# A change to a kernel

A Trainium2 kernel in Tile. Each change is traced through the code before it is run; then its result is given, and at the end why.

## The inputs

The reference program's inputs, by name, type and shape:

~~~text
L0_attn_x: float32 [8, 256, 128]
L0_attn_W_q: float32 [128, 128]
L0_attn_W_k: float32 [128, 128]
L0_attn_W_v: float32 [128, 128]
L0_ffn_Wr1: float32 [128, 64]
L0_ffn_br1: float32 [64]
L0_ffn_ln_scale: float32 [64]
L0_ffn_ln_bias: float32 [64]
L0_ffn_Wr2: float32 [64, 8]
L0_ffn_br2: float32 [8]
L0_ffn_W1: float32 [8, 128, 1024]
L0_ffn_b1: float32 [8, 1024]
L0_ffn_W2: float32 [8, 512, 128]
L0_ffn_b2: float32 [8, 128]
L1_attn_conv1_w: float32 [512, 1, 5]
L1_attn_conv1_b: float32 [512]
L1_attn_conv2_w: float32 [128, 4, 5]
L1_attn_conv2_b: float32 [128]
L1_attn_ln0_g: float32 [128]
L1_attn_ln0_b: float32 [128]
L1_attn_Wq: float32 [4, 128, 128]
L1_attn_bq: float32 [4, 128]
L1_attn_Wk: float32 [4, 128, 128]
L1_attn_bk: float32 [4, 128]
L1_attn_Wv: float32 [4, 128, 128]
L1_attn_bv: float32 [4, 128]
L1_attn_lnA_g: float32 [4, 128]
L1_attn_lnA_b: float32 [4, 128]
L1_attn_W1: float32 [128, 512]
L1_attn_b1: float32 [512]
L1_attn_W2: float32 [512, 128]
L1_attn_b2: float32 [128]
L1_attn_ln2_g: float32 [128]
L1_attn_ln2_b: float32 [128]
L1_ffn_w1_w: float32 [512, 128]
L1_ffn_w1_s: float32 [512]
L1_ffn_w2_w: float32 [512, 128]
L1_ffn_w2_s: float32 [512]
L1_ffn_h1_w: float32 [512, 512]
L1_ffn_h1_s: float32 [512]
L1_ffn_h2_w: float32 [512, 512]
L1_ffn_h2_s: float32 [512]
L1_ffn_w3_w: float32 [128, 512]
L1_ffn_w3_s: float32 [128]
~~~

## The kernel

This version passes the check below. Parts that the changes do not touch are left out, as marked.

~~~python
from contextlib import ExitStack
import numpy as np
import concourse.bass as bass
import concourse.tile as tile
from concourse import mybir
from concourse._compat import with_exitstack
from concourse.masks import make_identity
F32 = mybir.dt.float32
I32 = mybir.dt.int32
F16 = mybir.dt.float16
AF = mybir.ActivationFunctionType
ALU = mybir.AluOpType
AX = mybir.AxisListType
PSUM = bass.MemoryType.PSUM
P = 128
B, N, D = 8, 256, 128
T = B * N
NB = 4
TB = T // NB
NT = TB // P
BB = TB // N
E, F = 8, 512
FC = F // P
R = 64
L, NH = 4, 16
HD = D // NH
J, KW = 4, 5
PADN = N + KW - 1
CG = 32
NG = D // CG
SHIFT = 0.21
K = 2
NTT = T // P
UNITS = (K * T + E * (P - 1)) // P
SLOTS = UNITS * P
PAIRS, ODD = 16, 7
assert 2 * PAIRS + ODD == UNITS and ODD == E - 1
_singles = [(2 * PAIRS + i, 1) for i in range(ODD)]
_pairs = [(2 * i, 2) for i in range(PAIRS)]
TILES = _singles[:1] + sum((_pairs[3 * i : 3 * i + 3] + _singles[i + 1 : i + 2] for i in range(4)), [])
TILES += _pairs[12:] + _singles[5:]
NX = len(TILES)
AHEAD = 5
WP = {"w1": (0, 2 * F), "w2": (2 * F, 2 * F + FC * D)}
WP["b1"] = (WP["w2"][1], WP["w2"][1] + 2 * FC)
WP["b2"] = (WP["b1"][1], WP["b1"][1] + D)
WPACK = WP["b2"][1]
HALVES = np.concatenate([np.arange(0, D, 2), np.arange(1, D, 2)])
_COLS = [
    ("conv1_b", NG), ("conv2_b", 1),
    ("bq", L), ("bk", L), ("ln0_g", 1), ("ln0_b", 1), ("lnA_g", L), ("lnA_b", L), ("fb1", FC), ("fb2", 1), ("w1_s", FC), ("w2_s", FC), ("h1_s", FC), ("h2_s", FC), ("w3_s", 1),
]
_ROWS = [
    ("bv", L * D), ("ln2_g", D), ("ln2_b", D),
]
_TABS = [
    ("cosT", N), ("sinT", N), ("cos", NT * D), ("ssin", NT * D), ("heads", D), ("head", NH),
]
_MARKS = [
    ("rev", E), ("before", P), ("tile", 2), ("spare", UNITS), ("later", E * NTT), ("later2", 2 * E), ("full", E * T // P),
]
def _offsets(spec):
    at, found = 0, {}
    for name, n in spec:
        found[name] = (at, at + n)
        at += n
    return found, at
COLS, N_COLS = _offsets(_COLS)
ROWS, N_ROWS = _offsets(_ROWS)
TABS, N_TABS = _offsets(_TABS)
MARKS, N_MARKS = _offsets(_MARKS)
def _tables():
    inv = np.float32(1.0) / np.float32(10000.0) ** (np.arange(0, D, 2, dtype=np.float32) / np.float32(D))
    freqs = np.repeat(np.arange(N, dtype=np.float32)[:, None] * inv[None, :], 2, axis=-1).astype(np.float32)
    cos, sin = np.cos(freqs)[:, HALVES], np.sin(freqs)[:, HALVES]
    ssin = sin * np.where(np.arange(D) < D // 2, -1.0, 1.0).astype(np.float32)
    head = (HALVES[:, None] // HD == np.arange(NH)[None, :]).astype(np.float32)
    heads = np.repeat(head, HD, axis=1) / np.float32(N)
    def every(a):
        return np.tile(np.asarray(a, np.float32), (P, 1))
    def by_token(a):
        return np.tile(a.reshape(N // P, P, D).transpose(1, 0, 2).reshape(P, -1), (1, BB))
    parts = {
        "cosT": cos.T, "sinT": ssin.T, "cos": by_token(cos), "ssin": by_token(ssin), "heads": heads,
        "head": head / np.float32(N),
    }
    marks = {
        "rev": every(np.arange(E, 0, -1)),
        "before": np.triu(np.ones((P, P)), 1),
        "tile": np.pad(np.array([(u // 2, UNITS - u - n) for u, n in TILES]), ((0, P - NX), (0, 0))),
        "spare": K * T + np.arange(SLOTS).reshape(-1, P).T,
        "later": every(np.tile(np.arange(NTT) > 0, E)), "later2": every(np.tile(np.arange(E) > 0, 2)),
        "full": every(np.concatenate([np.tile(np.arange(h, T // P, 2) * P / N, E) for h in (1, 0)])),
    }
    tabs = np.concatenate([parts[n] for n, _ in _TABS], axis=1).astype(np.float32)
    marks = np.concatenate([marks[n] for n, _ in _MARKS], axis=1).astype(np.float32)
    token = [s * (np.arange(NTT)[None, :] * P + np.arange(P)[:, None] + 1) for s in (1, -1)]
    counts = np.concatenate([every(np.repeat(np.arange(P), K * NTT))] + token, axis=1).astype(np.float16)
    return {"tabs": tabs, "marks": marks, "counts": counts}
class Steps:
    HOP = {"PE": 170}
    def __init__(self, rings, look=0):
        self.rings = rings
        self.look = look
        self.steps, self.writers, self.users, self.tiles = [], {}, {}, {}
    def add(self, engine, cost, run, reads=(), writes=(), new=None, lag=0, bias=0, behind=()):
        i = len(self.steps)
        needs = {w for name in (*reads, *writes, *behind) for w in self.writers.get(name, ())}
        for name in {*reads, *writes}:
            self.users.setdefault(name, []).append(i)
        for name in writes:
            self.writers.setdefault(name, []).append(i)
        self.steps.append((engine, cost, run, needs, new or {}, lag, bias))
    def order(self):
        n = len(self.steps)
        rank, ahead, end = [0.0] * n, [[] for _ in range(n)], [None] * n
        for i, (_, _, _, needs, _, _, _) in enumerate(self.steps):
            for d in needs:
                ahead[d].append(i)
        for i in range(n - 1, -1, -1):
            engine, cost, _, _, _, lag, bias = self.steps[i]
            rank[i] = cost + lag + max((rank[j] for j in ahead[i]), default=0)
        missing = [len(s[3]) for s in self.steps]
        left = {name: len(u) for name, u in self.users.items()}
        over, free = {}, {}
        held = {ring: [None] * len(tiles) for ring, tiles in self.rings.items()}
        self.place = {}
        def since(name):
            return 0 if name is None else float("inf") if left[name] else over[name]
        ready, found = [i for i in range(n) if not missing[i]], []
        while ready:
            starts = {}
            for i in ready:
# ... lines 134 to 138 left out
                for ring in set(new.values()):
                    t = max(t, sorted(map(since, held[ring]))[list(new.values()).count(ring) - 1])
                if t < float("inf"):
                    starts.setdefault(engine, []).append((t, i))
            if not starts:
                raise AssertionError([(self.steps[i][0], self.steps[i][4], {r: [(n, left[n]) for n in held[r]] for r in self.steps[i][4].values()}) for i in ready])
            first = min(min(s)[0] for s in starts.values())
            t, i = max(
                ((t, i) for s in starts.values() if min(s)[0] == first for t, i in s if t <= first + self.look),
                key=lambda x: rank[x[1]] + self.steps[x[1]][6],
            )
# ... lines 150 to 153 left out
            for name, ring in new.items():
                had = held[ring]
                at = min(range(len(had)), key=lambda k: since(had[k]))
                had[at], self.place[name] = name, at
            for name in [name for name, u in self.users.items() if i in u]:
                left[name] -= 1
                over[name] = max(over.get(name, 0), end[i])
            for j in ahead[i]:
                missing[j] -= 1
                if not missing[j]:
                    ready.append(j)
        assert len(found) == n
        self.ends = end
        return found
    def trace(self):
        for i in self.order():
            _, _, run, _, new, _, _ = self.steps[i]
            for name, ring in new.items():
                self.tiles[name] = self.rings[ring][self.place[name]]
            run()
@with_exitstack
def tile_network(ctx: ExitStack, tc: tile.TileContext, a: dict, out: bass.AP):
    nc = tc.nc
    const = ctx.enter_context(tc.tile_pool(name="const", bufs=1))
    stream = ctx.enter_context(tc.tile_pool(name="stream", bufs=12))
    feat = ctx.enter_context(tc.tile_pool(name="feat", bufs=7))
    hidp = ctx.enter_context(tc.tile_pool(name="hid", bufs=5))
    small = ctx.enter_context(tc.tile_pool(name="small", bufs=6))
    psp = ctx.enter_context(tc.tile_pool(name="ps", bufs=8, space=PSUM))
    first = ctx.enter_context(ExitStack())
    once = first.enter_context(tc.tile_pool(name="once", bufs=1))
    expp = first.enter_context(tc.tile_pool(name="experts", bufs=4))
    dram = ctx.enter_context(tc.tile_pool(name="dram", bufs=1, space=bass.MemoryType.DRAM))
    tmpp = first.enter_context(tc.tile_pool(name="tmp", bufs=10))
    def res():
        return stream.tile([P, NT, D], F32, tag="res", name="res")
    def featT():
        return feat.tile([P, TB], F32, tag="featT", name="featT")
    def hidden():
        return hidp.tile([P, J * BB * PADN], F32, tag="hid", name="hid")
    def tmp():
        return tmpp.tile([P, TB], F32, tag="tmp", name="tmp")
    def ps():
        return psp.tile([P, TB], F32, tag="ps", name="ps")
    def by_tile(ap, n=NT):
        return ap.rearrange("p (i d) -> p i d", i=n)
    def load(shape, src, tag, pool=const):
        t = pool.tile(shape, F32, tag=tag, name=tag)
        nc.sync.dma_start(out=t, in_=src)
        return t
    ident = const.tile([P, P], F32, tag="ident", name="ident")
    make_identity(nc, ident)
    ones = const.tile([P, P], F32, tag="ones", name="ones")
    nc.gpsimd.memset(ones, 1.0 / N)
    shifts = const.tile([P, P], F32, tag="shifts", name="shifts")
    nc.gpsimd.memset(shifts, SHIFT)
    tiny = const.tile([P, 1], F32, tag="tiny", name="tiny")
    nc.gpsimd.memset(tiny, 1e-6)
    minus_half = const.tile([P, NT], F32, tag="minus_half", name="minus_half")
    nc.gpsimd.memset(minus_half, -0.5)
    def soon(shape, src, tag, pool=once):
        t = pool.tile(shape, F32, tag=tag, name=tag)
        nc.scalar.dma_start(out=t, in_=src)
        return t
    wqkv = soon([P, 3 * D], a["wqkv"], "wqkv")
    xTs, xs = [], []
    for blk in range(NB):
        xT = featT()
        nc.sync.dma_start(out=xT, in_=a["xT"][:, blk * TB : (blk + 1) * TB])
        xTs.append(xT)
    wr1 = soon([P, R], a["Wr1"], "wr1")
    biases = soon([P, R + E], a["biases"].partition_broadcast(P), "biases")
    wr2 = soon([2 * R, 2 * E], a["Wr2"], "wr2")
    lnr = soon([2 * R, 2], a["lnr"], "lnr")
    for blk in range(NB):
        x = res()
        nc.sync.dma_start(
            out=x, in_=a["x"][blk * TB : (blk + 1) * TB, :].rearrange("(i p) d -> p i d", p=P)
        )
        xs.append(x)
    marks = load([P, N_MARKS], a["marks"], "marks", once)
    counts = once.tile([P, (P + 1) * K * NTT], F16, tag="counts", name="counts")
    nc.sync.dma_start(out=counts, in_=a["counts"])
    cols = load([P, N_COLS], a["cols"], "cols")
    rows = load([P, N_ROWS], a["rows"].partition_broadcast(P), "rows")
# ... lines 239 to 242 left out
    fw1 = load([P, F], a["fW1"], "fw1")
    fw2 = load([P, FC, D], a["fW2"].rearrange("(c p) d -> p c d", p=P), "fw2")
    g1 = load([P, F], a["w1T"], "g1")
    g2 = load([P, F], a["w2T"], "g2")
    gh1 = load([P, FC, F], a["h1T"].rearrange("(c p) o -> p c o", p=P), "gh1")
    gh2 = load([P, FC, F], a["h2T"].rearrange("(c p) o -> p c o", p=P), "gh2")
    g3 = load([P, FC, D], a["w3T"].rearrange("(c p) o -> p c o", p=P), "g3")
    def col(name, i=0):
        at = COLS[name][0] + i
        return cols[:, at : at + 1]
    def row(name, i=0, n=None):
        at, end = ROWS[name]
        n = n or end - at
        return rows[:, at + i * n : at + (i + 1) * n]
    def tab(name):
        return tabs[:, TABS[name][0] : TABS[name][1]]
    def mark(name):
        return marks[:, MARKS[name][0] : MARKS[name][1]]
    taps1 = load([P, KW, J * CG], a["taps1"].rearrange("p (k m) -> p k m", k=KW), "taps1")
    taps2 = load([P, NG, KW, CG], a["taps2"].rearrange("p (g k c) -> p g k c", g=NG, k=KW), "taps2")
    def root(src, n, op, scalar):
        r = small.tile([P, n], F32, tag="root", name="root", bufs=12)
        nc.gpsimd.tensor_scalar(r, src, scalar, None, op)
        nc.gpsimd.tensor_tensor(r, r, minus_half[:, :n], ALU.pow)
        return r
    def moments(src):
        mv = small.tile([P, NT, 2], F32, tag="mv", name="mv")
        stats = small.tile([P, NT, 6], F32, tag="stats", name="stats")
        for i in range(NT):
            nc.vector.bn_stats(stats[:, i, :], src[:, i, :])
        for i in range(NT):
            nc.vector.bn_aggr(mv[:, i, :], stats[:, i, :])
        return mv
    def dense(w, src, n_in=1):
        p = ps()
        for c in range(n_in):
            nc.tensor.matmul(p, lhsT=w(c), rhs=src(c), start=(c == 0), stop=(c == n_in - 1))
        return p
    x1 = dram.tile([T, D], F32, tag="x1", name="x1")
    logits = once.tile([P, NB * NT, E], F32, tag="logits", name="logits")
    tiles = NT // BB
    wide = [P, NTT, E]
    def every(name):
        return once.tile([P, NTT, E], F32, tag=name, name=name)
    def each(name):
        return once.tile([P, NTT], F32, tag=name, name=name)
    key, rest = every("key"), every("rest")
    tops = once.tile([P, K, NTT, E], F32, tag="tops", name="tops")
    taken = once.tile([P, E, NTT], F32, tag="taken", name="taken")
    best = [each(f"best{k}") for k in range(K)]
    km, den = each("km"), each("den")
    share = [const.tile([P, NTT], F32, tag=f"share{k}", name=f"share{k}") for k in range(K)]
# ... lines 295 to 297 left out
        def spread(v):
            return v[:, at].unsqueeze(2).to_broadcast(wide)
# ... lines 300 to 313 left out
    cw = once.tile([P, R], F32, tag="cw", name="cw")
    nc.vector.scalar_tensor_tensor(cw, pc[:, :R], -float(N) / D, wr1, ALU.mult, ALU.add)
    for rows_of in (cw, biases[:, :R]):
        total = small.tile([P, 1], F32, tag="total", name="total")
# ... lines 318 to 320 left out
    nc.scalar.activation(once.tile([P, 1], F32, tag="warm", name="warm"), ones[:, 0:1], AF.Gelu_apprx_tanh)
    opening = Steps({"ps": [ps() for _ in range(8)]}, 150)
    def first_layer(blk):
        xT, x, w = xTs[blk], xs[blk], {}
        qkv = hidden()[:, : NT * 3 * D].rearrange("p (i s d) -> p i s d", i=NT, s=3)
        sq, sk = (small.tile([P, NT], F32, tag=f"sum{n}", name=f"sum{n}") for n in "qk")
        def do(engine, cost, run, reads="", writes="", later=0, new=""):
            def of(names):
                return [f"{n}.{blk}" for n in names.split()]
            opening.add(
                engine, cost, run, of(reads), of(writes) + of(new), {name: "ps" for name in of(new)}, bias=(0, -2500, -5500, -7500)[blk] - later
            )
        def T(name):
            return opening.tiles[f"{name}.{blk}"]
        def junk():
            return once.tile([P, D], F32, tag="junk", name="junk", bufs=4)
        for i in range(NT):
            def project(i=i):
                nc.tensor.matmul(T(f"pq{i}")[:, : 3 * D], lhsT=xT[:, i * P : (i + 1) * P], rhs=wqkv, start=True, stop=True)
            do("PE", 640, project, new=f"pq{i}")
            do("ACT", 480, lambda i=i: nc.scalar.copy(
                qkv[:, i].rearrange("p s d -> p (s d)"), T(f"pq{i}")[:, : 3 * D]), f"pq{i}", f"qkv{i}")
            if (blk, i) in ((2, 0), (2, 1), (2, 2), (2, 3), (3, 0), (3, 1), (3, 2), (3, 3)):
                do("ACT", 480, lambda i=i: nc.scalar.activation(
                    junk(), T(f"pq{i}")[:, D : 2 * D], AF.Square, scale=float(N) ** 0.5, accum_out=sk[:, i : i + 1]
                ), f"pq{i}", f"sk{i}")
            else:
                do("DVE", 370, lambda i=i: nc.vector.tensor_tensor_reduce(
                    junk(), qkv[:, i, 1, :], qkv[:, i, 1, :], float(N), 0.0, ALU.mult, ALU.add, sk[:, i : i + 1]
                ), f"qkv{i}", f"sk{i}")
            do("ACT", 480, lambda i=i: nc.scalar.activation(
                junk(), T(f"pq{i}")[:, :D], AF.Square, scale=float(N) ** 0.5, accum_out=sq[:, i : i + 1]), f"pq{i}", f"sq{i}")
        def keep(name, value):
            w[name] = value
# ... lines 355 to 357 left out
        def keys_values():
            w["kv"] = by_tile(tmp())
            nc.vector.tensor_mul(w["kv"], qkv[:, :, 1, :], qkv[:, :, 2, :])
        do("DVE", 690, keys_values, tiles_of(f"qkv{i}" for i in range(NT)), "kv")
        def sums():
            for b in range(BB):
                for i in range(tiles):
                    n = b * tiles + i
                    nc.tensor.matmul(
                        T("feats")[:, b * D : (b + 1) * D], lhsT=w["rk"][:, n : n + 1].to_broadcast([P, P]), rhs=w["kv"][:, n, :],
                        start=(i == 0), stop=(i == tiles - 1),
                    )
        do("PE", 1050, sums, "rk kv", new="feats")
        def attend():
            w["s"] = by_tile(tmp())
            for b in range(BB):
                at = slice(b * tiles, (b + 1) * tiles)
                nc.vector.tensor_mul(
                    w["s"][:, at, :], qkv[:, at, 0, :], T("feats")[:, b * D : (b + 1) * D].unsqueeze(1).to_broadcast([P, tiles, D])
                )
        do("DVE", 740, attend, "feats", "qf")
        def residual():
            for i in range(NT):
                s = w["s"][:, i, :]
                nc.vector.scalar_tensor_tensor(s, s, w["rq"][:, i : i + 1], x[:, i, :], ALU.mult, ALU.add)
# ... lines 383 to 385 left out
        def turned_s():
            for i in range(NT):
                nc.tensor.transpose(T("p")[:, i * P : (i + 1) * P], w["s"][:, i, :], ident)
        do("PE", 600, turned_s, "s", new="p")
        def copied():
            w["sT"] = featT()
            nc.scalar.copy(w["sT"], T("p"))
        do("ACT", 570, copied, "p", "sT")
        def router():
            for i in range(NT):
                nc.tensor.matmul(T("pr")[:, i * R : (i + 1) * R], lhsT=w["sT"][:, i * P : (i + 1) * P], rhs=cw, start=True, stop=True)
        do("PE", 1000, router, "sT", new="pr")
        def shifted():
            w["shift"] = small.tile([P, NT], F32, tag="shift", name="shift")
            nc.gpsimd.tensor_scalar(w["shift"], w["mv"][:, :, 0], -1.0, None, ALU.mult)
            nc.gpsimd.tensor_tensor(w["shift"], w["shift"], w["rstd"], ALU.mult)
        do("POOL", 440, shifted, "mv rstd", "shift", later=0)
        def normed():
            xs[blk] = res()
            for i in range(NT):
                nc.scalar.activation(
                    xs[blk][:, i, :], w["s"][:, i, :], AF.Identity, bias=w["shift"][:, i : i + 1], scale=w["rstd"][:, i : i + 1]
                )
        do("ACT", 1700, normed, "s shift", "x1", later=0)
        do("SP", 600, lambda: nc.sync.dma_start(
            out=x1[blk * TB : (blk + 1) * TB, :].rearrange("(i p) d -> p i d", p=P), in_=xs[blk]), "x1", "x1out")
        def scaled():
            w["h"] = tmp()[:, : NT * R].rearrange("p (i r) -> p i r", i=NT)
            for i in range(NT):
                nc.vector.scalar_tensor_tensor(
                    w["h"][:, i, :], T("pr")[:, i * R : (i + 1) * R], w["rstd"][:, i : i + 1], biases[:, :R], ALU.mult, ALU.add)
# ... lines 417 to 419 left out
        def scaled2():
            w["hn"] = tmp()[:, : NT * R]
            nc.vector.tensor_mul(
                w["hn"].rearrange("p (i r) -> p i r", i=NT), w["h"], w["rstd2"].unsqueeze(2).to_broadcast([P, NT, R])
            )
        do("DVE", 410, scaled2, "h rstd2", "hn")
        def turned():
            for i in range(NT // 2):
                at = slice(i * P, (i + 1) * P)
                nc.tensor.transpose(T("pT")[:, at], w["hn"][:, at], ident)
        do("PE", 450, turned, "hn", new="pT")
        def gelu():
            w["hT"] = tmp()[:, : NT // 2 * P]
            nc.scalar.activation(w["hT"], T("pT")[:, : NT // 2 * P], AF.Gelu_apprx_tanh, bias=lnr[:, 1:2], scale=lnr[:, 0:1])
        do("ACT", 500, gelu, "pT", "hT")
        def choices():
            for i in range(0, NT, 2):
                nc.tensor.matmul(
                    T("pl")[:, i * E : (i + 2) * E], lhsT=w["hT"][:, i // 2 * P : (i // 2 + 1) * P], rhs=wr2, start=True, stop=True
                )
# ... lines 440 to 445 left out
    for part in range(1):
# ... lines 447 to 450 left out
        )
    with tc.manual_schedule():
        opening.trace()
    def busy(p):
        return nc.tensor.matmul(p, lhsT=ident, rhs=tab("cos"), start=True, stop=True)
    with tc.manual_schedule():
        upto = once.tile([P, E, NTT], F32, tag="upto", name="upto")
# ... lines 458 to 463 left out
        nc.tensor.matmul(pc[:, E : 2 * E], lhsT=mark("before"), rhs=per_lane, start=True, stop=True)
# ... lines 465 to 467 left out
        def few(name, n=E, dt=F32):
            return once.tile([P, n], dt, tag=name, name=name)
        over = once.tile([P, 2, E, T // P // 2], F32, tag="over", name="over")
        nc.vector.tensor_tensor(
            over, mark("full").rearrange("p (h e j) -> p h e j", h=2, e=E),
            pc[:, 0:E].unsqueeze(1).unsqueeze(3).to_broadcast([P, 2, E, T // P // 2]), ALU.is_lt,
        )
        own, ends, begin = (once.tile([P, 2, E], F32, tag=n, name=n) for n in ("own", "ends", "begin"))
        base, past, leap = few("base"), few("past"), few("leap")
        nc.vector.tensor_reduce(own, over, AX.X, ALU.add)
        nc.vector.tensor_sub(own[:, 1], own[:, 1], own[:, 0])
        nc.vector.tensor_tensor_scan(
            ends.rearrange("p h e -> p (h e)"), mark("later2"), own.rearrange("p h e -> p (h e)"), 0.0, ALU.mult, ALU.add
        )
        ended = once.tile([P, 2, E], F32, tag="ended", name="ended")
        for h in range(2):
            nc.gpsimd.tensor_scalar(ended[:, h], ends[:, h], mark("tile")[:, h : h + 1], None, ALU.is_le)
        n = E
        while n > 1:
            n //= 2
            nc.gpsimd.tensor_add(ended[:, :, :n], ended[:, :, :n], ended[:, :, n : 2 * n])
        owners = few("owners", 1, I32)
        nc.gpsimd.tensor_scalar(owners, ended[:, 0, 0:1], ended[:, 1, 0:1], float(E - 1), ALU.min, ALU.min)
        nc.vector.tensor_sub(begin, ends, own)
        nc.vector.tensor_scalar(base, begin[:, 0], 2.0 * P, -1.0, ALU.mult, ALU.add)
        nc.vector.tensor_add(base, base, pc[:, E : 2 * E])
        nc.vector.tensor_add(upto, upto, base.unsqueeze(2).to_broadcast([P, E, NTT]))
        nc.vector.tensor_scalar(past, ends[:, 0], 2.0 * P, None, ALU.mult)
        nc.vector.scalar_tensor_tensor(leap, begin[:, 1], float(P), past, ALU.mult, ALU.add)
        nc.vector.tensor_scalar(leap, leap, -1.0, float((UNITS - 1) * P), ALU.mult, ALU.add)
        nc.vector.tensor_tensor(taken, upto, past.unsqueeze(2).to_broadcast([P, E, NTT]), ALU.is_ge)
        nc.vector.tensor_mul(taken, taken, leap.unsqueeze(2).to_broadcast([P, E, NTT]))
        nc.vector.tensor_add(upto, upto, taken)
        at = once.tile([P, K, NTT, E], F32, tag="at", name="at")
        nc.vector.tensor_mul(at, tops, upto.rearrange("p e i -> p i e").unsqueeze(1).to_broadcast([P, K, NTT, E]))
        slot = once.tile([P, K, NTT], F32, tag="slot", name="slot")
        nc.vector.tensor_reduce(slot, at, AX.X, ALU.add)
        slots = once.tile([P, K, NTT], I32, tag="slots", name="slots")
        nc.vector.tensor_copy(slots, slot)
        KN = K * NTT
        NC = UNITS
        hi, hi16, lo16 = few("hi", KN, I32), few("hi16", KN, F16), few("lo16", KN, F16)
        flat = slots.rearrange("p k i -> p (k i)")
        nc.vector.tensor_single_scalar(hi, flat, P.bit_length() - 1, ALU.logical_shift_right)
        nc.vector.tensor_copy(hi16, hi)
        nc.vector.scalar_tensor_tensor(lo16, hi, -float(P), flat, ALU.mult, ALU.add)
        number = counts[:, : P * KN].rearrange("p (s n) -> p s n", n=KN)
        token = counts[:, P * KN :]
        oh_lo = hidden()[:, : P * KN // 2].bitcast(F16).rearrange("p (s n) -> p s n", n=KN)
        oh_hi = once.tile([P, NC, KN], F16, tag="oh_hi", name="oh_hi")
        pt = ps()
# ... lines 519 to 530 left out
        source = const.tile([P, NC], I32, tag="source", name="source")
        size = few("size", NC)
        nc.vector.tensor_scalar(size, pt[:, :NC], -1.0, -1.0, ALU.mult, ALU.add)
        nc.vector.scalar_tensor_tensor(size, pt[:, :NC], 1.0, size, ALU.subtract, ALU.max)
        nc.vector.tensor_scalar_max(source, size, 0.0)
    with tc.manual_schedule():
        kth, spare = few("kth", NC), few("spare", NC)
        nc.vector.tensor_scalar(kth, pt[:, :NC], 0.0, float(T), ALU.is_lt, ALU.mult)
        nc.vector.scalar_tensor_tensor(spare, pt[:, :NC], 0.0, mark("spare"), ALU.is_equal, ALU.mult)
        nc.vector.tensor_add(kth, kth, spare)
        dest = const.tile([P, NC], I32, tag="dest", name="dest")
# ... lines 542 to 544 left out
        nc.scalar.activation(once.tile([P, 1], F32, tag="warm2", name="warm2"), m2[:, 0:1], AF.Gelu_apprx_tanh)
# ... lines 546 to 548 left out
    ys = dram.tile([K * T + SLOTS, D], F32, tag="ys", name="ys")
    scattered = []
    keep = tc.keep_in_program_order
    weights, rows_in, landed, featured, gate = {}, {}, {}, {}, {}
    last_load = [None]
    def part(t, name, at, n):
        return weights[t][:, WP[name][0] + at : WP[name][0] + at + n]
    def by_unit(ap, n):
        return ap.rearrange("p (j d) -> p j d", j=n)
    def fetch_weights(t):
        done = last_load[0]
        e = nc.sync.value_load(owners[t : t + 1, 0:1], min_val=0, max_val=E - 1)
        if done is not None:
            traced = [i for i in nc.cur_bb.bb.instructions if i.engine == done.engine]
            behind = traced[[i.name for i in traced].index(done.name) + 1]
            tc.add_manual_dep(
                behind, done.name,
                mybir.DependencyInfo(mybir.DependencyClass.NoSync, mybir.DependencyReason.DATA), reason="in order",
            )
        weights[t] = hidden()[:, :WPACK]
        load = nc.sync.dma_start(out=weights[t], in_=a["experts"][bass.ds(e, 1)].rearrange("o p c -> (o p) c"))
        keep(load)
        last_load[0] = load.ins
        if 2 <= t < AHEAD:
            tc.add_manual_dep(
                load.ins, landed[t - 2].ins.name,
                mybir.DependencyInfo(mybir.DependencyClass.Sync, mybir.DependencyReason.DATA), reason="rows first",
            )
    def fetch_rows(t):
        first_unit, n = TILES[t]
        rows_in[t] = expp.tile([P, 2, D], F32, tag="xg", name="xg", bufs=AHEAD)
        for j in range(n):
            u = first_unit + j
            landed[t] = nc.gpsimd.indirect_dma_start(
                out=rows_in[t][:, j, :], out_offset=None, in_=x1,
                in_offset=bass.IndirectOffsetOnAxis(ap=source[:, u : u + 1], axis=0),
            )
    def turn(t):
        xg, n = rows_in.pop(t), TILES[t][1]
        p = ps()
        for j in range(n):
            keep(nc.tensor.transpose(p[:, j * P : (j + 1) * P], xg[:, j, :], ident))
        xT = featured[t] = expp.tile([P, 2 * P], F32, tag="xT", name="xT", bufs=2)
        keep(nc.scalar.copy(xT[:, : n * P], p[:, : n * P]))
    def widen(t):
        m = TILES[t][1] * P
        xT = featured.pop(t)[:, :m]
        g = gate[t] = expp.tile([P, FC, 2 * P], F32, tag="gate", name="gate", bufs=2)
        for c in range(FC):
            p = ps()
            for half in (1, 0):
                keep(nc.tensor.matmul(
                    p[:, half * m : (half + 1) * m], lhsT=part(t, "w1", half * F + c * P, P), rhs=xT,
                    start=True, stop=True,
                ))
            gl = expp.tile([P, 2 * P], F32, tag="gl", name="gl", bufs=4)[:, :m]
            keep(nc.scalar.activation(gl, p[:, m : 2 * m], AF.Gelu_apprx_tanh, bias=part(t, "b1", FC + c, 1)))
            keep(nc.vector.scalar_tensor_tensor(g[:, c, :m], p[:, :m], part(t, "b1", c, 1), gl, ALU.add, ALU.mult))
    def narrow(t):
        g, (first_unit, n) = gate.pop(t), TILES[t]
        p = ps()
        for j in range(n):
            for c in range(FC):
                keep(nc.tensor.matmul(
                    p[:, j * D : (j + 1) * D], lhsT=g[:, c, j * P : (j + 1) * P], rhs=part(t, "w2", c * D, D),
                    start=(c == 0), stop=(c == FC - 1),
                ))
        y = expp.tile([P, 2 * D], F32, tag="y", name="y", bufs=3)
        y = by_unit(y[:, : n * D], n)
        keep(nc.vector.tensor_add(
            y, by_unit(p[:, : n * D], n), part(t, "b2", 0, D).unsqueeze(1).to_broadcast([P, n, D])
        ))
        for j in range(n):
            u = first_unit + j
            put = nc.gpsimd.indirect_dma_start(
                out=ys, out_offset=bass.IndirectOffsetOnAxis(ap=dest[:, u : u + 1], axis=0),
                in_=y[:, j, :], in_offset=None,
            )
            for other in scattered:
                tc.declare_no_dep(put.ins, other.ins, reason="disjoint rows")
            scattered.append(put)
    for t in range(2):
        fetch_weights(t)
    for t in range(AHEAD):
        fetch_rows(t)
        if t >= 2:
            fetch_weights(t)
    for t in range(NX + 2):
        steps = [(turn, t), (widen, t - 1), (narrow, t - 2)]
        if t < 4:
            steps = [steps[i] for i in ((1, 2, 0) if t < 3 else (2, 1, 0))]
        for step, tile_ in steps:
            if 0 <= tile_ < NX:
                step(tile_)
        if t >= 2:
            if t - 2 + AHEAD < NX:
                fetch_rows(t - 2 + AHEAD)
                fetch_weights(t - 2 + AHEAD)
    first.close()
    tmpp = ctx.enter_context(tc.tile_pool(name="tmp1", bufs=1))
    tiles = NT // BB
    per_batch = [P, BB, N]
    cosT = tab("cosT").unsqueeze(1).to_broadcast(per_batch)
    sinT = tab("sinT").unsqueeze(1).to_broadcast(per_batch)
    HD2 = D // 2
    halves = ((slice(0, HD2), slice(HD2, D)), (slice(HD2, D), slice(0, HD2)))
    def by_batch(ap):
        return ap.rearrange("p (b n) -> p b n", b=BB)
    def chunked(ap):
        return ap[:, : FC * TB].rearrange("p (c t) -> p c t", c=FC)
    half = const.tile([P, FC], F32, tag="half", name="half")
    both = const.tile([P, FC], F32, tag="both", name="both")
    nc.vector.tensor_scalar(half, cols[:, COLS["w1_s"][0] : COLS["w1_s"][1]], 0.5, None, ALU.mult)
    nc.vector.tensor_mul(both, half, cols[:, COLS["w2_s"][0] : COLS["w2_s"][1]])
    def stock(n, shape, tag, pool=tmpp):
        return [pool.tile(shape, F32, tag=f"{tag}{i}", name=f"{tag}{i}", bufs=1) for i in range(n)]
    plan = Steps(look=0, rings={
        "ps": [psp.tile([P, TB], F32, tag="ps", name="ps") for _ in range(8)], "tmp": stock(21, [P, TB], "t"),
        "hid": [hidp.tile([P, J * BB * PADN], F32, tag="hid", name="hid") for _ in range(5)],
        "featT": [feat.tile([P, TB], F32, tag="featT", name="featT") for _ in range(7)],
# ... lines 669 to 673 left out
    def second_layer(blk):
        def of(names):
            return [n if "." in n else f"{n}.{blk}" for n in names.split()]
        def do(engine, cost, run, reads="", writes="", lag=0, behind="", later=0, **new):
            plan.add(
                engine, cost, run, of(reads), of(writes) + of(" ".join(new)),
                {f"{n}.{blk}": ring for n, ring in new.items()}, lag, (0, -10000, -12500, -16500)[blk] - later, of(behind),
            )
        def T(name):
            return v[f"{name}.{blk}"]
        def keep_as(name, value):
            v[f"{name}.{blk}"] = value
        def moments_of(src, mv, n=NT, at=0, cost=1240, more=""):
            def run():
                m = small.tile([P, NT, 2], F32, tag="mv", name="mv")[:, :n]
                stats = small.tile([P, NT, 6], F32, tag="stats", name="stats")
                for i in range(n):
                    nc.vector.bn_stats(stats[:, i, :], by_tile(T(src))[:, at + i, :])
                for i in range(n):
                    nc.vector.bn_aggr(m[:, i, :], stats[:, i, :])
                keep_as(mv, m)
            do("DVE", cost * n // NT, run, f"{src} {more}", mv)
        def root_of(mv, r, eps, n=NT):
            do("POOL", 1350, lambda: keep_as(r, root(T(mv)[:, :, 1], n, ALU.add, eps)), mv, r)
        def shift_of(mv, r, sh):
            def run():
                shift = small.tile([P, NT], F32, tag="shift", name="shift")
                nc.gpsimd.tensor_scalar(shift, T(mv)[:, :, 0], -1.0, None, ALU.mult)
                nc.gpsimd.tensor_tensor(shift, shift, T(r), ALU.mult)
                keep_as(sh, shift)
            do("POOL", 620, run, f"{mv} {r}", sh)
        def centre(dst, src, mv, r, n=NT, at=0, cost=1120, out="", **new):
            def run():
                for i in range(n):
                    nc.vector.tensor_scalar(
                        by_tile(T(dst))[:, at + i, :], by_tile(T(src))[:, at + i, :], T(mv)[:, i, 0:1], T(r)[:, i : i + 1],
                        ALU.subtract, ALU.mult,
                    )
            do("DVE", cost * n // NT, run, f"{src} {mv} {r}" + (f" {dst}" if out else ""), out or ("" if dst in new else dst), **new)
        def scale_shift(dst, src, r, sh):
            def run():
                for i in range(NT):
                    nc.scalar.activation(
                        by_tile(T(dst))[:, i, :], by_tile(T(src))[:, i, :], AF.Identity, bias=T(sh)[:, i : i + 1],
                        scale=T(r)[:, i : i + 1],
                    )
            do("ACT", 1700, run, f"{src} {r} {sh}", dst)
        def turn(dst, src, n=NT, at=0, more="", behind=""):
            def run():
                for i in range(at, at + n):
                    nc.tensor.transpose(T(dst)[:, i * P : (i + 1) * P], T(src)[:, i * P : (i + 1) * P], ident)
            do("PE", 590 * n // NT, run, f"{src} {more}", behind=behind, **{dst: "ps"})
        def product(dst, w, src, step=0, of_=1, new=True, at=slice(0, TB)):
            def run():
                nc.tensor.matmul(T(dst)[:, at], lhsT=w(), rhs=src(), start=(step == 0), stop=(step == of_ - 1))
            return run
# ... lines 730 to 732 left out
        for h in range(parts):
            def fetch(h=h, n=n):
                for k, queue in enumerate((nc.sync, nc.scalar if blk == 0 else nc.sync)):
# ... lines 736 to 741 left out
                    if blk == 1:
                        for name in soonest:
                            tc.add_manual_dep(
# ... lines 745 to 748 left out
        for h in range(parts):
            for i in range(h * n, (h + 1) * n):
                def combine(i=i):
                    at = blk * NT + i
                    s, x = by_tile(T("s"))[:, i, :], xs[blk][:, i, :]
                    nc.vector.scalar_tensor_tensor(s, T("got")[:, i, 0, :], m1[:, at : at + 1], x, ALU.mult, ALU.add)
                    nc.vector.scalar_tensor_tensor(s, T("got")[:, i, 1, :], m2[:, at : at + 1], s, ALU.mult, ALU.add)
                do("DVE", 600, combine, f"got got{h}" + (" s" if i else ""), f"s_{h}",
                   behind="x_0.0" if blk or h else "", **({} if i else {"s": "tmp"}))
            if blk == 0 and h == parts - 1:
                do("ACT", 1500, lambda: nc.scalar.activation(
                    small.tile([P, 1], F32, tag="warm", name="warm"), T("s")[:, 0:1], AF.Gelu), f"s s_{h}", "")
            moments_of("s", f"mvc{h}", n, h * n, more=f"s_{h}")
            root_of(f"mvc{h}", f"rc{h}", 1e-5, n)
            if h == 0:
                def own():
                    keep_as("x", res().rearrange("p i d -> p (i d)"))
                do("DVE", 0, own, "", "x")
                def padded():
                    for t in (T("xp"), T("wide").rearrange("p (g b n) -> p g b n", g=NG, b=BB)):
                        nc.vector.memset(t[..., 0:2], 0.0)
                        nc.vector.memset(t[..., N + 2 : N + 4], 0.0)
                do("DVE", 200, padded, xp="xp", wide="hid")
            centre("x", "s", f"mvc{h}", f"rc{h}", n, h * n, out=f"x_{h}")
            turn(f"px{h}", "x", n, h * n, more=f"x_{h}", behind="pc_1.0" if blk == 1 else "")
            at = slice(h * per, (h + 1) * per)
            do("ACT", 600 if parts == 1 else 380, lambda h=h, at=at: nc.scalar.copy(
                T("xp")[:, at, 2 : N + 2], by_batch(T(f"px{h}"))[:, at, :]), f"px{h} xp", f"xp_{h}")
        for h in range(parts):
            def conv1(h=h):
                at = slice(h * per, (h + 1) * per)
                for k in range(KW):
                    for g in range(NG):
                        on = slice(g * CG, (g + 1) * CG)
                        nc.tensor.matmul(
                            by_batch(T(f"pg{g}"))[:, at, :], lhsT=taps1[on, k, :], rhs=T("xp")[on, at, k : k + N],
                            start=(k == 0), stop=(k == KW - 1), tile_position=(g * CG, 0),
                        )
# ... lines 787 to 791 left out
                def gelu1(g=g, at=at):
                    h1 = T("wide").rearrange("p (g b n) -> p g b n", g=NG, b=BB)
                    nc.scalar.activation(h1[:, g, at, 2 : N + 2], by_batch(T(f"pg{g}"))[:, at, :], AF.Gelu, bias=col("conv1_b", g))
                do("ACT", 640 if parts == 1 else 400, gelu1, f"pg{g} pg_{h} wide", f"hg{g}_{h}")
            def conv2(at=at):
                h1 = T("wide").rearrange("p (g b n) -> p g b n", g=NG, b=BB)
                for k in range(KW):
                    for g in range(NG):
                        nc.tensor.matmul(
                            by_batch(T("pc"))[g * CG : (g + 1) * CG, at, :], lhsT=taps2[:, g, k, :], rhs=h1[:, g, at, k : k + N],
                            start=(k == 0), stop=(k == KW - 1), tile_position=(0, g * CG),
                        )
# ... lines 804 to 814 left out
        def affine(dst, p, g, b):
            do("ACT", 770, lambda: nc.scalar.activation(T(dst), T(p), AF.Identity, bias=b, scale=g), p, **{dst: "featT"})
        affine("h0", "pn0", col("ln0_g"), col("ln0_b"))
        def attention(l, hT, out):
            def t(name):
                return T(f"{name}{l}")
            def do_(engine, cost, run, reads="", writes="", **new):
                def named(names):
                    return " ".join(n if n in (hT, out) else f"{n}{l}" for n in names.split())
                do(engine, cost, run, named(reads), named(writes), **{n if n == out else f"{n}{l}": r for n, r in new.items()})
            do_("PE", 860, lambda: nc.tensor.matmul(t("pk"), lhsT=wk[:, l, :], rhs=T(hT), start=True, stop=True), hT, pk="ps")
            def gelu_k():
                ksum = small.tile([P, BB], F32, tag="ksum", name="ksum")
                keep_as(f"ksum{l}", ksum)
                for b in range(BB):
                    at = slice(b * N, (b + 1) * N)
                    nc.scalar.activation(t("kT")[:, at], t("pk")[:, at], AF.Gelu, bias=col("bk", l), accum_out=ksum[:, b : b + 1])
# ... lines 832 to 834 left out
            def exchange():
                for mine, other in halves:
                    nc.scalar.copy(t("pq")[mine, :], t("q")[other, :])
            do_("ACT", 1340, exchange, "q", "pq")
            def times_v():
                for i in range(NT):
                    nc.tensor.matmul(
                        t("pv")[:, i * D : (i + 1) * D], lhsT=T(hT)[:, i * P : (i + 1) * P], rhs=wv[:, l, :], start=True, stop=True
                    )
# ... lines 844 to 847 left out
            def mean():
                means = small.tile([P, BB, NH], F32, tag="means", name="means")
                keep_as(f"means{l}", means)
                nc.gpsimd.tensor_scalar(t("ksum"), t("ksum"), SHIFT * N, None, ALU.add)
                nc.gpsimd.tensor_tensor(
                    means, t("ksum").unsqueeze(2).to_broadcast([P, BB, NH]),
                    tab("head").unsqueeze(1).to_broadcast([P, BB, NH]), ALU.mult,
                )
            do_("POOL", 560, mean, "ksum", "means")
            def turn_k():
                for i in range(NT):
                    nc.tensor.transpose(t("kp")[:, i * P : (i + 1) * P], t("kT")[:, i * P : (i + 1) * P], ident)
# ... lines 860 to 863 left out
            def sine_k():
                for mine, other in halves:
                    nc.vector.scalar_tensor_tensor(
                        by_tile(t("ks"))[:, :, mine], by_tile(t("kp"))[:, :, other], SHIFT, by_tile(tab("ssin"))[:, :, mine],
                        ALU.add, ALU.mult,
                    )
# ... lines 870 to 876 left out
            def k_v():
                for b in range(BB):
                    for i in range(tiles):
                        at = slice((b * tiles + i) * D, (b * tiles + i + 1) * D)
                        nc.tensor.matmul(
                            t("pkv")[:, b * D : (b + 1) * D], lhsT=t("kr")[:, at], rhs=t("v")[:, at],
                            start=(i == 0), stop=(i == tiles - 1),
                        )
# ... lines 885 to 889 left out
            def denominators():
                means, pd = t("means"), t("pd")
                nc.tensor.matmul(
                    pd[:, : NT * NH], lhsT=shifts, rhs=means.unsqueeze(2).to_broadcast([P, BB, tiles, NH]), start=True, stop=False
                )
                for i in range(NT):
                    nc.tensor.matmul(
                        pd[:, i * NH : (i + 1) * NH], lhsT=t("q")[:, i * P : (i + 1) * P], rhs=means[:, i // tiles, :],
                        start=False, stop=(i == NT - 1),
                    )
            do_("PE", 1250, denominators, "means q", pd="ps")
            def guarded():
                z = small.tile([P, NT * NH], F32, tag="z", name="z")
                keep_as(f"z{l}", z)
                nc.scalar.activation(z, t("pd")[:, : NT * NH], AF.Identity, bias=tiny)
            do_("ACT", 260, guarded, "pd", "z")
            do_("DVE", 380, lambda: nc.vector.reciprocal(t("z"), t("z")), "z", "z")
            def numerators():
                for i in range(NT):
                    nc.tensor.matmul(
                        t("po")[:, i * P : (i + 1) * P], lhsT=t("qr")[:, i * P : (i + 1) * P], rhs=t("kvh")[:, i // tiles, :],
                        start=True, stop=True,
                    )
# ... lines 913 to 917 left out
            def back():
                for i in range(NT):
                    nc.tensor.transpose(t("pr")[:, i * P : (i + 1) * P], T(hT)[:, i * P : (i + 1) * P], ident)
# ... lines 921 to 934 left out
            def gelu_f(c=c):
                nc.scalar.activation(chunked(T("f"))[:, c, :], T(f"pf{c}"), AF.Gelu, bias=col("fb1", c))
# ... lines 937 to 948 left out
        def scaled_g():
            for i in range(NT):
                nc.vector.scalar_tensor_tensor(
                    by_tile(T("nf"))[:, i, :], by_tile(T("psf"))[:, i, :], T("mvf")[:, i, 0:1], row("ln2_g"), ALU.subtract, ALU.mult
                )
        do("DVE", 1400, scaled_g, "psf mvf", nf="tmp")
        def add_xb():
            for i in range(NT):
                n = by_tile(T("nf"))[:, i, :]
                nc.vector.scalar_tensor_tensor(n, n, T("rf")[:, i : i + 1], by_tile(T("xb"))[:, i, :], ALU.mult, ALU.add)
# ... lines 959 to 975 left out
        def chunk(name, c):
            return chunked(T(name))[:, c, :] if name in ("g", "w") else T(f"{name}{c}")
# ... lines 978 to 996 left out
        def own_y():
            keep_as("y", res().rearrange("p i d -> p (i d)"))
# ... lines 999 to 1012 left out
            def store(h=h):
                at = blk * TB + h * n * P
                nc.sync.dma_start(
                    out=out[at : at + n * P, :].rearrange("(i p) d -> p i d", p=P), in_=by_tile(T("y"))[:, h * n : (h + 1) * n, :]
                )
# ... lines 1018 to 1024 left out
def _laid_out(v):
    def by_col(x):
        return x.reshape(-1, P).T
    def by_group(x):
        return np.moveaxis(x, (2, 1), (0, 1)).reshape(P, -1)
# ... lines 1030 to 1039 left out
    experts = np.concatenate(
        [
            v["L0_ffn_W1"],
            v["L0_ffn_W2"].reshape(E, FC, P, D).transpose(0, 2, 1, 3).reshape(E, P, FC * D),
            v["L0_ffn_b1"].reshape(E, 2 * FC, P).transpose(0, 2, 1),
            np.repeat(v["L0_ffn_b2"][:, None, :], P, axis=1),
# ... lines 1046 to 1060 left out
    return {
# ... lines 1062 to 1066 left out
        "lnr": np.tile(np.stack([v["L0_ffn_ln_scale"], v["L0_ffn_ln_bias"]], axis=1), (2, 1)),
# ... lines 1068 to 1075 left out
def kernel(**inputs):
# ... lines 1077 to 1080 left out
    for name, x in _laid_out({n: np.asarray(x) for n, x in inputs.items()}).items():
        x = np.ascontiguousarray(x)
        arrays[f"in_{name}_dram"] = x
        aps[name] = nc.dram_tensor(f"in_{name}_dram", x.shape, mybir.dt.from_np(x.dtype), kind="ExternalInput").ap()
    out = nc.dram_tensor("out_0_dram", (T, D), F32, kind="ExternalOutput").ap()
# ... lines 1086 to 1090 left out
~~~

## The check

Each version is built for the chip and then run in the instruction-level simulator with its race detector on. The run must end, and the outputs must be finite and agree with the reference within bounds. A version can fail by a data race, a semaphore race, a deadlock, NaN or inf, wrong values, a read of memory that it has not written, or a refusal by the build. The simulator fills memory that was never written with NaN and refuses most reads of bytes that still belong to an earlier tile. Tile gives a tile its slot at its first write; tiles of one tag take their slots in the order in which the code first writes them, while other ready work may be reordered; a deadlock over slots is found when the kernel is built. The race detector takes semaphore waits and drains, with what follows from them, as order. Queue order serves between TensorE's matmuls and transposes, except in the row-tile case below; on another engine it does not order a compute instruction's write after an earlier compute instruction's read, whatever the distance. It also counts as data races, when nothing orders them, two engines on one PSUM bank and 32-partition quadrant, reads included; two matmuls from different row tiles of one tiling mode into one bank and quadrant; and two Pool instructions in which different Q7 cores both read or both write the same 16 partitions, the cores being counted from each operand's start partition. A wait on an engine's compute instruction covers its earlier compute instructions. Most reads of SBUF or PSUM bytes last written under another tensor's name are refused, padding included.

## Change 1, to the kernel above

~~~diff
--- before.py
+++ after.py
@@ -37,9 +37,10 @@
 assert 2 * PAIRS + ODD == UNITS and ODD == E - 1
 _singles = [(2 * PAIRS + i, 1) for i in range(ODD)]
 _pairs = [(2 * i, 2) for i in range(PAIRS)]
-TILES = _singles[:1] + sum((_pairs[3 * i : 3 * i + 3] + _singles[i + 1 : i + 2] for i in range(4)), [])
-TILES += _pairs[12:] + _singles[5:]
-NX = len(TILES)
+TILES = _singles[2:3] + sum((_pairs[4 * i : 4 * i + 4] + _singles[i + 3 : i + 4] for i in range(2)), [])
+TILES += _pairs[8:] + _singles[5:]
+TILES += _singles[:2]
+NX = len(TILES) - 2
 AHEAD = 5
 WP = {"w1": (0, 2 * F), "w2": (2 * F, 2 * F + FC * D)}
 WP["b1"] = (WP["w2"][1], WP["w2"][1] + 2 * FC)
@@ -87,7 +88,7 @@
     marks = {
         "rev": every(np.arange(E, 0, -1)),
         "before": np.triu(np.ones((P, P)), 1),
-        "tile": np.pad(np.array([(u // 2, UNITS - u - n) for u, n in TILES]), ((0, P - NX), (0, 0))),
+        "tile": np.pad(np.array([(u // 2, UNITS - u - n) for u, n in TILES]), ((0, P - len(TILES)), (0, 0))),
         "spare": K * T + np.arange(SLOTS).reshape(-1, P).T,
         "later": every(np.tile(np.arange(NTT) > 0, E)), "later2": every(np.tile(np.arange(E) > 0, 2)),
         "full": every(np.concatenate([np.tile(np.arange(h, T // P, 2) * P / N, E) for h in (1, 0)])),
@@ -486,6 +487,8 @@
         while n > 1:
             n //= 2
             nc.gpsimd.tensor_add(ended[:, :, :n], ended[:, :, :n], ended[:, :, n : 2 * n])
+        used = few("used", 1, I32)
+        nc.gpsimd.tensor_scalar(used, ended[:, 0, 0:1], ended[:, 1, 0:1], float(E), ALU.min, ALU.is_lt)
         owners = few("owners", 1, I32)
         nc.gpsimd.tensor_scalar(owners, ended[:, 0, 0:1], ended[:, 1, 0:1], float(E - 1), ALU.min, ALU.min)
         nc.vector.tensor_sub(begin, ends, own)
@@ -575,25 +578,27 @@
                 mybir.DependencyInfo(mybir.DependencyClass.Sync, mybir.DependencyReason.DATA), reason="rows first",
             )
     def fetch_rows(t):
+        rows_in[t] = expp.tile([P, 2, D], F32, tag="xg", name="xg", bufs=AHEAD)
+        gather(t, rows_in[t])
+    def gather(t, xg):
         first_unit, n = TILES[t]
-        rows_in[t] = expp.tile([P, 2, D], F32, tag="xg", name="xg", bufs=AHEAD)
         for j in range(n):
             u = first_unit + j
             landed[t] = nc.gpsimd.indirect_dma_start(
-                out=rows_in[t][:, j, :], out_offset=None, in_=x1,
+                out=xg[:, j, :], out_offset=None, in_=x1,
                 in_offset=bass.IndirectOffsetOnAxis(ap=source[:, u : u + 1], axis=0),
             )
-    def turn(t):
+    def turn(t, xT=None):
         xg, n = rows_in.pop(t), TILES[t][1]
         p = ps()
         for j in range(n):
             keep(nc.tensor.transpose(p[:, j * P : (j + 1) * P], xg[:, j, :], ident))
-        xT = featured[t] = expp.tile([P, 2 * P], F32, tag="xT", name="xT", bufs=2)
+        xT = featured[t] = xT or expp.tile([P, 2 * P], F32, tag="xT", name="xT", bufs=2)
         keep(nc.scalar.copy(xT[:, : n * P], p[:, : n * P]))
-    def widen(t):
+    def widen(t, g=None):
         m = TILES[t][1] * P
         xT = featured.pop(t)[:, :m]
-        g = gate[t] = expp.tile([P, FC, 2 * P], F32, tag="gate", name="gate", bufs=2)
+        g = gate[t] = g or expp.tile([P, FC, 2 * P], F32, tag="gate", name="gate", bufs=2)
         for c in range(FC):
             p = ps()
             for half in (1, 0):
@@ -604,7 +609,7 @@
             gl = expp.tile([P, 2 * P], F32, tag="gl", name="gl", bufs=4)[:, :m]
             keep(nc.scalar.activation(gl, p[:, m : 2 * m], AF.Gelu_apprx_tanh, bias=part(t, "b1", FC + c, 1)))
             keep(nc.vector.scalar_tensor_tensor(g[:, c, :m], p[:, :m], part(t, "b1", c, 1), gl, ALU.add, ALU.mult))
-    def narrow(t):
+    def narrow(t, y=None):
         g, (first_unit, n) = gate.pop(t), TILES[t]
         p = ps()
         for j in range(n):
@@ -613,7 +618,7 @@
                     p[:, j * D : (j + 1) * D], lhsT=g[:, c, j * P : (j + 1) * P], rhs=part(t, "w2", c * D, D),
                     start=(c == 0), stop=(c == FC - 1),
                 ))
-        y = expp.tile([P, 2 * D], F32, tag="y", name="y", bufs=3)
+        y = y or expp.tile([P, 2 * D], F32, tag="y", name="y", bufs=3)
         y = by_unit(y[:, : n * D], n)
         keep(nc.vector.tensor_add(
             y, by_unit(p[:, : n * D], n), part(t, "b2", 0, D).unsqueeze(1).to_broadcast([P, n, D])
@@ -627,12 +632,26 @@
             for other in scattered:
                 tc.declare_no_dep(put.ins, other.ins, reason="disjoint rows")
             scattered.append(put)
+    def seldom():
+        w = weights[NX] = weights[NX + 1] = hidden()[:, :WPACK]
+        xg = rows_in[NX] = rows_in[NX + 1] = expp.tile([P, 2, D], F32, tag="xg", name="xg", bufs=AHEAD)
+        xT = expp.tile([P, 2 * P], F32, tag="xT", name="xT", bufs=2)
+        g = gate[NX] = gate[NX + 1] = expp.tile([P, FC, 2 * P], F32, tag="gate", name="gate", bufs=2)
+        y = expp.tile([P, 2 * D], F32, tag="y", name="y", bufs=3)
+        for t in (NX, NX + 1):
+            e = nc.sync.value_load(owners[t : t + 1, 0:1], min_val=0, max_val=E - 1)
+            nc.sync.dma_start(out=w, in_=a["experts"][bass.ds(e, 1)].rearrange("o p c -> (o p) c"))
+            gather(t, xg)
+            turn(t, xT)
+            widen(t, g)
+            narrow(t, y)
     for t in range(2):
         fetch_weights(t)
     for t in range(AHEAD):
         fetch_rows(t)
         if t >= 2:
             fetch_weights(t)
+    more = nc.values_load(used[NX + 1 : NX + 2, 0:1], min_val=0, max_val=1)
     for t in range(NX + 2):
         steps = [(turn, t), (widen, t - 1), (narrow, t - 2)]
         if t < 4:
@@ -640,6 +659,9 @@
         for step, tile_ in steps:
             if 0 <= tile_ < NX:
                 step(tile_)
+        if t == 12:
+            with tc.If(more > 0, preferred_fallthrough_block=False):
+                seldom()
         if t >= 2:
             if t - 2 + AHEAD < NX:
                 fetch_rows(t - 2 + AHEAD)
~~~

### Trace

1. Hunks in order.
 - `TILES` is reordered, with singles 0 and 1 last. `NX = len(TILES) - 2`.
 - The `"tile"` mark is padded by `P - len(TILES)`.
 - New `used` [P,1] I32 in `once`, written on Pool beside `owners`.
 - `fetch_rows` is split into the tile allocation and `gather`.
 - `turn`, `widen` and `narrow` take an optional `xT`, `g` or `y`.
 - New `seldom()` takes one tile each of tags hid, xg, xT, gate and y, plus ps and gl, and runs two units.
 - `more = nc.values_load(used[NX + 1 : NX + 2, 0:1], ...)`.
 - At `t == 12`, `tc.If(more > 0, ...)` holds `seldom()`.

2. Tile counts. `UNITS` = (4096 + 1016) // 128 = 39, which is 16 pairs and 7 singles. The new list is s2, pairs 0-3, s3, pairs 4-7, s4, pairs 8-15, s5, s6, s0, s1: 1+4+1+4+1+8+2+2 = 23 entries. Every unit appears once. `NX` = 21, so tiles 21 and 22 are s0 and s1. The mark gets 23 + 105 = 128 rows. The old `P - NX` would have given 130, and the edited expression closes that.

3. Does `used` at row 22 cover both tiles? For single i, `u` = 32 + i and the second mark is 39 - u - 1 = 6 - i. So s0 is odd unit 6, s1 is odd unit 5 and s6 is odd unit 0. The `leap` line starts odd units at `(UNITS - 1) * P` and goes downward, which agrees. A tile has an owner when fewer than 8 experts have ended. For singles `u // 2` is at least 16, so every pair count has ended and the minimum is the odd count. s0 is in use only with seven odd experts, and then s1 is in use too. Row 22 being 1 is therefore the right condition for both. With five or fewer odd experts neither unit holds a token, so no token's slot names its rows of `ys`.

4. Is `used` legal and written before its read? It has `owners`' operands and engine: SBUF inputs, a [P,1] pointer scalar, then an immediate. `min` followed by `is_lt` against 8.0 gives 0 or 1, within `max_val=1`. It stands after the `while n > 1` loop, so `ended[:, h, 0]` is the full sum. Reader and writer start at partition 0, so each Q7 core reads what it wrote. `values_load` is a traced read of that tile, so it is ordered after the write. Growth in SBUF is one padded column.

5. Slots at `t == 12`. Before the If, turn 12, widen 11 and narrow 10 are traced, and weights 0..14 have been fetched.
 - hid, 5 slots: 10..14 were held. narrow 10 is the last reader of 10, so `w` can have that slot.
 - xg, 5 slots: 13 and 14 stay live, and there is room.
 - xT, 2 slots: 12 is live; 11 was last read by widen 11.
 - gate, 2 slots: 11 is live; 10 was last read by narrow 10.
 - y, 3 slots: earlier ones leave with their scatters.
 Does anything that frees these slots come after the If? No: each freeing reader precedes it. After it, weights 15 takes `w`'s slot or that of weights 11. xT 13 and gate 12 find the slots `seldom` gives back. No cycle over slots shows.

6. Inside `seldom`, trip t = 21 then t = 22. `rows_in[21]` and `rows_in[22]` are the same tile, popped once each. `gate[t] = g or ...` reassigns the same tile, and `featured[t]` is set by `turn`. Both tiles have n = 1: `gather` writes `xg[:, 0, :]`, `turn` transposes only that, `copy` writes 128 columns, and `widen` reads `[:, :m]` with m = 128. No unwritten column is read. On trip 22 the weight load overwrites `w` after narrow 21's reads. The gather overwrites `xg` after the transpose, and `tensor_add` overwrites `y` after scatter 21 reads it. These are tracked accesses to one tile. `declare_no_dep` names only scatter pairs, whose rows are disjoint, so the `y` ordering stays.

7. PSUM in `seldom`. Each `ps()` is a [P,512] F32 tile, one whole bank. widen's halves occupy columns 0..255 of one bank, both with `start=True`. The Trainium skill's PSUM page says a first matmul clears the bits of the bank, not its data, and the second half does not accumulate onto the first, so nothing is lost. narrow has one four-step group for n = 1. Readers follow their producers through tile dependencies.

8. Neighbours on SP. In `fetch_weights(5)`, `behind` is the SP instruction after load 4. With `values_load` traced between, that becomes the load of `more` rather than the read of `owners[5]`. Does this break an order? The edge is NoSync and only steers the schedule; the weight loads keep their own order as the first writes of tiles of one tag. It costs at most timing.

9. The same lookup after the If: `fetch_weights(15)` runs `traced = [... nc.cur_bb.bb.instructions ...]` and then `.index(done.name)`, with `done` = load 14, traced before the If. If the current block after the If were a fresh one, the name would be absent and the build would stop. An If handled as one scheduled unit inside the enclosing block would leave the lookup whole. The printed lines do not settle which holds, and the Trainium skill does not say. This stays the open risk.

10. Ordering out of the If. Later reads of `ys` in the second layer must follow the scatters in `seldom`. Those are tracked writes to the same DRAM tile, and only scatter-to-scatter edges were waived. The fetch lines are partly left out. When the branch is not taken, later users of the shared slots need only earlier work.

11. Weighing. The arithmetic of the tile order, the condition, the slots and the reuse inside the branch all close. The riskiest new access is the second trip's write of `w`, `xg` and `y` in single buffers, closed by the tracked reads in `turn`, `widen`, `narrow(t, y)` and its scatter. The block lookup of step 9 is the one possible fault, and it would be a build failure. The forecast is a pass, with moderate confidence.

Verdict before the run: it passes the check (chance of passing: 57 in 100).

### Result

The version passed the check.

## Why change 1 passed

A near version deadlocked:

~~~text
DeadlockException: Deadlock detected!
Tile hid_1516 (needed by I-1515, BassTileConditionalBlock from kernel.py::657) is waiting for a slot of tag 'hid' (without tag= or offset=, a tile's tag is its name) of pool 'hid' (bufs=5); all of that tag's slots are held by hid_1254, hid_1319, hid_1384, hid_1448, hid_1513.
If the tiles on a line above must be live at the same time, raise bufs= for their tag or give some of them another tag.
  line 1108, in kernel: with tile.TileContext(nc) as tc:
~~~

From that version to this one:

~~~diff
--- before.py
+++ after.py
@@ -654,7 +654,4 @@
     more = nc.values_load(used[NX + 1 : NX + 2, 0:1], min_val=0, max_val=1)
     for t in range(NX + 2):
-        if t == 12:
-            with tc.If(more > 0, preferred_fallthrough_block=False):
-                seldom()
         steps = [(turn, t), (widen, t - 1), (narrow, t - 2)]
         if t < 4:
@@ -663,4 +660,7 @@
             if 0 <= tile_ < NX:
                 step(tile_)
+        if t == 12:
+            with tc.If(more > 0, preferred_fallthrough_block=False):
+                seldom()
         if t >= 2:
             if t - 2 + AHEAD < NX:
~~~

The place most easily broken is where the branch stands. `seldom()` takes one tile of tag `hid`, and that pool has five slots. At the end of `t == 11` the loop has fetched weights up to tile 14, so tiles 10 to 14 fill the pool. The last reader of tile 10 is `narrow(10)`, run in the `t == 12` steps.

In the passing version those steps come before `if t == 12:`, and `fetch_weights(15)` comes after it. The slot of tile 10 is therefore freed by work that precedes the block.

The near version differs only in having the `tc.If` above `steps = [...]`. There `narrow(10)` follows the block. Its message says that `hid_1516`, needed by the `BassTileConditionalBlock`, waits while five named tiles hold every slot. They are most likely weights 10 to 14; the message gives no tile numbers. That the `keep` order stops `narrow(10)` from passing the block is likely too.

The deciding rule, from the message and the language's account of `If` as one scheduled unit: every slot the block needs must be freed by work that can run before it.

On a chip. No chip run of this version is shown, and a pass in the simulator leaves that open.

The trace in hindsight. The forecast was right. Step 5 decided it: it lists tiles 10 to 14 in the five `hid` slots, names `narrow` 10 as the reader that frees one, and notes that each freeing reader precedes the If. Step 11 ranks the single-buffer reuse in `seldom` above this, yet the near version shows the position to be the tight spot. Step 3 reaches the right condition, but part of its reasoning is false. The pair counts need not all have ended at unit 32. `own[:, 0]` takes a pair for any remainder above 128 tokens, so there can be up to 19 pairs (seven experts with 385 tokens and one with 1401, for example), and pair 16 then occupies units 32 and 33, which are s0 and s1. These units can therefore hold tokens with five or fewer odd experts. The `min` with `ended[:, 0, 0:1]` covers that case, so row 22 is still 1 whenever either unit is in use. The result settles the doubt of step 9: the `traced` lookup by `fetch_weights(15)` after the branch did not stop the build. Step 9 was left open on unprinted builder behaviour, and step 10 touched fetch lines that are partly left out.

To carry over. When a conditional block that takes pool tiles is put into a software-pipelined loop, count each tag's live tiles at that exact point. Check that the last reader freeing a needed slot stands before the block.
